# A change to a kernel

A Trainium2 kernel in raw Bass. Each change is traced through the code before it is run; then its result is given, and at the end why.

## The inputs

From the reference program:

~~~python
kernel_name = 'mk_seq_postln_d1_jaxref_r4_10acc4'
_drawn_inputs = setup_inputs
def setup_inputs(seed: int=0):
    np.random.seed(seed)
    _w = jnp.asarray
    def _L0_attn_setup():
        import jax, jax.numpy as jnp
        import numpy as np
        D_MODEL = 256
        D_STATE = 16
        D_CONV = 4
        EXPAND = 2
        D_INNER = EXPAND * D_MODEL
        DT_RANK = D_MODEL // 16
        BATCH = 4
        SEQ = 512
        key = jax.random.key(seed)
        ks = jax.random.split(key, 9)
        s = lambda k, shape, sc: jax.random.normal(k, shape, jnp.float32) * sc
        x = s(ks[0], (BATCH, SEQ, D_MODEL), 1.0)
        W_in = s(ks[1], (2 * D_INNER, D_MODEL), D_MODEL ** (-0.5))
        conv_w = s(ks[2], (D_INNER, D_CONV), D_CONV ** (-0.5))
        conv_b = s(ks[3], (D_INNER,), 0.02)
        W_xproj = s(ks[4], (DT_RANK + 2 * D_STATE, D_INNER), D_INNER ** (-0.5))
        W_dt = s(ks[5], (D_INNER, DT_RANK), DT_RANK ** (-0.5))
        b_dt = jax.random.uniform(ks[6], (D_INNER,), jnp.float32, -4.0, -1.0)
        A_log = jnp.log(jnp.tile(jnp.arange(1, D_STATE + 1, dtype=jnp.float32), (D_INNER, 1)))
        D_skip = jnp.ones((D_INNER,), jnp.float32)
        W_out = s(ks[7], (D_MODEL, D_INNER), D_INNER ** (-0.5))
        return dict(x=x, W_in=W_in, conv_w=conv_w, conv_b=conv_b, W_xproj=W_xproj, W_dt=W_dt, b_dt=b_dt, A_log=A_log, D_skip=D_skip, W_out=W_out)
    _L0_attn_in = _L0_attn_setup()
    def _L0_ffn_setup():
        import jax, jax.numpy as jnp
        import numpy as np
        DIM = 256
        HIDDEN = 768
        SCALE = 1.0 / 127.0
        def _dequant(w_int, dtype):
            return w_int.astype(dtype) * jnp.asarray(SCALE, dtype)
        key = jax.random.key(seed)
        k_x, k_g, k_u, k_d = jax.random.split(key, 4)
        x = jax.random.normal(k_x, (4, 512, DIM), dtype=jnp.float32)
        w_gate = jax.random.randint(k_g, (HIDDEN, DIM), -127, 128, dtype=jnp.int32)
        w_up = jax.random.randint(k_u, (HIDDEN, DIM), -127, 128, dtype=jnp.int32)
        w_down = jax.random.randint(k_d, (DIM, HIDDEN), -127, 128, dtype=jnp.int32)
        return {'x': x, 'w_gate': w_gate, 'w_up': w_up, 'w_down': w_down}
    _L0_ffn_in = _L0_ffn_setup()
    _d = {'L0_attn_x': _L0_attn_in['x'], 'L0_attn_W_in': _L0_attn_in['W_in'], 'L0_attn_conv_w': _L0_attn_in['conv_w'], 'L0_attn_conv_b': _L0_attn_in['conv_b'], 'L0_attn_W_xproj': _L0_attn_in['W_xproj'], 'L0_attn_W_dt': _L0_attn_in['W_dt'], 'L0_attn_b_dt': _L0_attn_in['b_dt'], 'L0_attn_A_log': _L0_attn_in['A_log'], 'L0_attn_D_skip': _L0_attn_in['D_skip'], 'L0_attn_W_out': _L0_attn_in['W_out'], 'L0_ffn_w_gate': _L0_ffn_in['w_gate'], 'L0_ffn_w_up': _L0_ffn_in['w_up'], 'L0_ffn_w_down': _L0_ffn_in['w_down']}
    _x0 = _d['L0_attn_x']
    _d['L0_attn_x'] = jax.random.normal(jax.random.fold_in(jax.random.key(seed), 1), (8, 1024, 256), dtype=_x0.dtype)
    del _x0
    return _d
def setup_inputs(seed=0):
    import zlib
    import numpy as np
    out = dict(_drawn_inputs(seed))
    spreads = {'L0_attn_D_skip': (1.0, 0.2)}
    factors = {'L0_attn_conv_b': 4.852}
    for name, (base, spread) in spreads.items():
        noise = np.random.default_rng([zlib.crc32(name.encode()), seed]).standard_normal(out[name].shape)
        drawn = base * np.exp(spread * noise) if base else spread * noise
        out[name] = jnp.asarray(drawn.astype(out[name].dtype))
    for name, factor in factors.items():
        out[name] = (out[name] * factor).astype(out[name].dtype)
    return out
~~~

## The kernel

This version passes the check below. Parts that the changes do not touch are left out, as marked.

~~~python
from contextlib import ExitStack
import concourse.bass as bass
from concourse import mybir
P = 128
T = 512
TB = T // P
TS = 32
DM = 256
DI = 512
CB = DI // P
N = 16
R = 16
KW = 4
HD = 768
HB = HD // P
DH = DM // P
EPS = 1e-5
QUADS = CB * N // 4
STEPS = CB * N
EXP_LN_SET = "natural_log_exp_and_others"
ALU = mybir.AluOpType
ACT = mybir.ActivationFunctionType
F32 = mybir.dt.float32
I32 = mybir.dt.int32
PE_SIDE = {
    (0, 0): ("xi", 0), (0, 1): ("gT", 0), (0, 2): ("xi", 1), (0, 3): ("gT", 1),
    (1, 0): ("xi", 2), (1, 1): ("gT", 2), (1, 2): ("xi", 3), (1, 3): ("gT", 3),
    (2, 0): ("z", 0), (2, 1): ("out", 0), (2, 2): ("z", 1), (2, 3): ("out", 1),
    (3, 0): ("z", 2), (3, 1): ("out", 2), (3, 2): ("z", 3), (3, 3): ("out", 3),
    (5, 1): ("x1T", 0), (5, 2): ("xproj", 0), (5, 3): ("x1T", 1),
    (6, 1): ("dt", 0), (6, 2): ("gate", 0), (6, 3): ("up", 0),
    (7, 1): ("dt", 1), (7, 2): ("gate", 1), (7, 3): ("up", 1),
    (8, 1): ("dt", 2), (8, 2): ("gate", 2), (8, 3): ("up", 2),
    (9, 1): ("dt", 3), (9, 2): ("gate", 3), (9, 3): ("up", 3),
    (10, 1): ("gate", 4), (10, 2): ("up", 4), (11, 1): ("gate", 5), (11, 2): ("up", 5),
    (12, 1): ("down", 0), (12, 3): ("down", 1), (13, 1): ("down", 2), (13, 3): ("down", 3),
}
ACT_SIDE = {
    (0, 1): ("xi", 0), (0, 2): ("gT", 0), (0, 3): ("xi", 1),
    (1, 0): ("gT", 1), (1, 1): ("xi", 2), (1, 2): ("gT", 2), (1, 3): ("xi", 3),
    (2, 0): ("gT", 3), (2, 1): ("z", 0), (2, 3): ("z", 1), (3, 1): ("z", 2), (3, 3): ("z", 3),
    (4, 0): ("silu", 0),
    (5, 2): ("x1T", 0), (5, 3): ("xproj", 0), (6, 0): ("x1T", 1),
    (6, 3): ("tanh", 0), (7, 3): ("tanh", 1), (8, 3): ("tanh", 2), (9, 3): ("tanh", 3),
    (10, 2): ("tanh", 4), (11, 2): ("tanh", 5),
    (12, 0): ("log", 0), (13, 2): ("log", 1),
}
DVE_SIDE = {
    (0, 0): [("dt_half", 1)], (0, 2): [("conv", 0, 0)], (0, 3): [("conv", 0, 1)],
    (1, 0): [("conv", 1, 0)], (1, 1): [("conv", 1, 1), ("gate_y", 3)],
    (1, 2): [("conv", 2, 0)], (1, 3): [("conv", 2, 1)],
    (2, 0): [("conv", 3, 0)], (2, 1): [("conv", 3, 1)], (2, 2): [("r1", 0)],
    (3, 0): [("r1", 1)], (3, 2): [("r1", 2)], (4, 0): [("r1", 3)], (4, 3): [("norm1", 0)],
    (5, 1): [("gate_y", 0)], (6, 2): [("xb", 0)], (7, 0): [("gs", 0)], (7, 1): [("hid", 0)],
    (7, 2): [("xb", 1)], (8, 0): [("gs", 1)], (8, 1): [("hid", 1)],
    (8, 2): [("xb", 2)], (9, 0): [("gs", 2)], (9, 1): [("gate_y", 1), ("hid", 2)],
    (9, 2): [("xb", 3)], (9, 3): [("min", 0)], (10, 0): [("gs", 3)], (10, 1): [("hid", 3)],
    (10, 3): [("gs", 4)], (11, 0): [("hid", 4)], (11, 3): [("gs", 5)], (12, 0): [("hid", 5)],
    (12, 2): [("dt_half", 0), ("min", 1)],
    (12, 3): [("r2", 0)], (13, 1): [("gate_y", 2), ("r2", 1)], (13, 3): [("r2", 2)],
    (14, 1): [("r2", 3)], (15, 0): [("norm2", 0)],
}
class Chunk:
    def __init__(self, row, half):
        self.row, self.half = row, half
    def __add__(self, d):
        return Chunk(self.row, self.half + d)
    @property
    def parity(self):
        return self.half % 2
    def count(self, per, i):
        return self.row * (2 * per) + (self.half * per + i)
    def tokens(self):
        return self.row * (2 * T) + self.half * T
def wait(eng, sem, value):
    if not isinstance(value, int) or value > 0:
        eng.wait_ge(sem, value)
def decay_bank(parity, i):
    return (i + parity) % 3
def decay_before(parity, i):
    if i >= 3:
        return i - 3
    bank = decay_bank(parity, i)
    return max(j for j in range(STEPS) if decay_bank(1 - parity, j) == bank) - STEPS
def mamba_ffn(nc, x, xT, W_inT, conv_w, conv_b, W_xT, W_dtT, b_dt, A_log, D_skip, W_outT,
              w_gT, w_uT, w_dT, out):
    ROWS = x.shape[0] // (2 * T)
    bc_dram = nc.dram_tensor("bc_scratch", [2 * N, T], F32, kind="Internal").ap()
    with ExitStack() as ctx:
        def sb(name, shape, dt=F32):
            return ctx.enter_context(nc.sbuf_tensor(name, shape, dt))
        def pb(name):
            return ctx.enter_context(nc.psum_tensor(name, [P, 512], F32))
        def sem(name):
            return ctx.enter_context(nc.semaphore(name))
# ... lines 96 to 115 left out
        xi = sb("xi", [P, 2, KW - 1 + T])
# ... lines 117 to 131 left out
        hid = sb("hid", [P, HB, T])
# ... lines 133 to 151 left out
        v_xb = sem("v_xb"); v_mn = sem("v_mn"); v_dt = sem("v_dt"); v_dtu = sem("v_dtu")
# ... lines 153 to 171 left out
        ALL_LOADED = 16 * len(loads)
        SETUP_V = 8
        block = ctx.enter_context(nc.Block())
        @block.sync
        def _(eng):
            def load_xt(k):
                eng.dma_start(xt[:, k.parity, :, :],
                              xT[:, bass.ds(k.tokens(), T)].rearrange("(a p) t -> p a t", p=P))\
                   .then_inc(l_xt[k.parity], 16)
            def spread_bc(k):
                wait(eng, a_dbl, k.count(1, 1))
                eng.dma_start(bc_dram, dbl[R:R + 2 * N, :]).then_inc(st_bc, 16)
                wait(eng, st_bc, k.count(16, 16))
                for n in range(N):
                    g, s = n // 4, n % 4
                    eng.dma_start(c_col[s:P - 3 + s:4, g, :], bc_dram[N + n, :].rearrange("(b t) -> t b", t=TS),
                                  allow_slow_non_contiguous=True).then_inc(l_c, 16)
            def load_b(g):
                src = bc_dram[4 * g:4 * g + 4, :].rearrange("(o n) t -> o n t", o=1)
                eng.dma_start(b_all[:, 4 * g:4 * g + 4, :], src.to_broadcast([P, 4, T]))\
                   .then_inc(l_b[g], 16)
            def store(k):
                wait(eng, v_o, k.count(4, 4))
                eng.dma_start(out[bass.ds(k.tokens(), T), :].rearrange("(a p) d -> p a d", p=P),
                              res[:, :, :]).then_inc(st_out, 16)
            def load_res(k):
                wait(eng, st_out, k.count(16, 0))
                eng.dma_start(res[:, :, :],
                              x[bass.ds(k.tokens(), T), :].rearrange("(a p) d -> p a d", p=P))\
                   .then_inc(l_res, 16)
            def chunk(k, tail, head, more):
                if tail:
                    load_res(k + -1)
                if head:
                    spread_bc(k + 1)
                if more:
                    if tail:
                        wait(eng, p_up, k.count(6, 0))
                    else:
                        wait(eng, p_z, k.count(4, 4))
                    load_xt(k + 2)
                if head:
                    for g in range(4):
                        wait(eng, g_dr, k.count(32, 24 + 2 * g + 2))
                        load_b(g)
                if tail:
                    store(k + -1)
            for dst, src in loads:
                eng.dma_start(dst, src).then_inc(l_w, 16)
            load_xt(Chunk(0, 0))
            load_xt(Chunk(0, 1))
            spread_bc(Chunk(0, 0))
            for g in range(4):
                load_b(g)
            for half in range(2):
                chunk(Chunk(0, half), half == 1, True, True)
            with eng.Fori(1, ROWS - 1) as row:
                for half in range(2):
                    chunk(Chunk(row, half), True, True, True)
            for half in range(2):
                chunk(Chunk(ROWS - 1, half), True, half == 0, False)
            kl = Chunk(ROWS - 1, 1)
            load_res(kl)
            store(kl)
            eng.wait_ge(st_out, 2 * ROWS * 16)
        @block.gpsimd
        def _(eng):
            def drive_unit(k, j):
                cb, n = j // 8, 2 * (j % 8)
                wait(eng, v_h, k.count(STEPS, 2 * (j - 4) + 2))
                if cb == 0 and n % 4 == 0:
                    wait(eng, l_b[n // 4], k.count(16, 16))
                if j % 16 == 0:
                    wait(eng, v_dtu, k.count(2, j // 16 + 1))
                src = dtu[:, cb, :].rearrange("p (o t) -> p o t", o=1).to_broadcast([P, 2, T])
                nc.gpsimd.tensor_tensor(drive[:, j % 4, :, :], src, b_all[:, n:n + 2, :],
                                        ALU.mult).then_inc(g_dr, 1)
            def diagonals(k, g):
                if g == 0:
                    wait(eng, l_c, k.count(16 * N, 16 * N))
                wait(eng, p_y, k.count(64, -64 + 4 * (12 + g) + 4))
                mask = of_token[:, :].rearrange("p (o t) -> p o t", o=1).to_broadcast([P, N, TS])
                col = c_col[:, g, :].rearrange("p (b o) -> p b o", o=1).to_broadcast([P, N, TS])
                nc.gpsimd.tensor_tensor(diag_c[:, g, :, :], mask, col, ALU.mult).then_inc(g_dc, 1)
            def inverse_std(k, norm):
                wait(eng, (v_s1, v_s2)[norm], k.count(8, 8))
                nc.gpsimd.tensor_tensor(var[:, norm, :], mv[:, norm, :, 1], eps[:, :], ALU.add)\
                  .then_inc(g_n[norm], 1)
                eng.wait_ge(g_n[norm], k.count(2, 1))
                nc.gpsimd.tensor_tensor(rstd[:, norm, :], var[:, norm, :], half_neg[:, :], ALU.pow)\
                  .then_inc(g_n[norm], 1)
            def chunk(k, tail, head):
                for q in range(QUADS):
                    drive_unit(k, 2 * q)
                    drive_unit(k, 2 * q + 1)
                    if q in (0, 1):
                        diagonals(k, q + 2)
                    if q == 4 and tail:
                        inverse_std(k + -1, 0)
                    if q == 14 and tail:
                        inverse_std(k + -1, 1)
                    if q in (14, 15) and head:
                        diagonals(k + 1, q - 14)
            nc.gpsimd.memset(ident[:, :], 0.0).then_inc(g_set, 1)
            nc.gpsimd.memset(half_neg[:, :], -0.5).then_inc(g_set, 1)
            nc.gpsimd.memset(eps[:, :], EPS).then_inc(g_set, 1)
            nc.gpsimd.memset(of_token[:, :], 1.0).then_inc(g_set, 1)
# ... lines 279 to 282 left out
            for base, sign in ((0, 1), (3, -1)):
                nc.gpsimd.affine_select(out=of_token[:, :], in_=of_token[:, :], compare_op=ALU.is_ge,
                                        fill=0.0, base=base, pattern=[[-4 * sign, TS]],
                                        channel_multiplier=sign).then_inc(g_set, 1)
                eng.wait_ge(g_set, 6 if sign > 0 else 7)
            diagonals(Chunk(0, 0), 0)
            diagonals(Chunk(0, 0), 1)
            for half in range(2):
                chunk(Chunk(0, half), half == 1, True)
            with eng.Fori(1, ROWS - 1) as row:
                for half in range(2):
                    chunk(Chunk(row, half), True, True)
            for half in range(2):
                chunk(Chunk(ROWS - 1, half), True, half == 0)
            inverse_std(Chunk(ROWS - 1, 1), 0)
            inverse_std(Chunk(ROWS - 1, 1), 1)
        @block.scalar
        def _(eng):
            act = nc.scalar.activation
            def decay_step(k, i):
                cb, n = i // N, i % N
                wait(eng, v_h, k.count(STEPS, decay_before(k.parity, i) + 1))
                if i % 32 == 0:
                    wait(eng, v_dt, k.count(2, i // 32 + 1))
                act(decay[decay_bank(k.parity, i)][:, :], dt[:, cb, :], ACT.Exp,
                    scale=a_neg[:, cb, n:n + 1]).then_inc(a_da, 1)
            def evacuate(k, g):
                wait(eng, p_t, k.count(64, g + 1))
                wait(eng, p_y, k.count(64, g - 3))
                act(hT[:, g % 4, :], tp[g % 2][:, :], ACT.Copy).then_inc(a_ev, 1)
            def copy_xi(k, cb):
                wait(eng, p_xi, k.count(4, cb + 1))
                if cb >= 2:
                    wait(eng, v_conv, k.count(24, 6 * (cb - 1)))
                else:
                    wait(eng, v_dt, k.count(2, 0))
                act(xi[:, cb % 2, KW - 1:], bx[:, :], ACT.Copy).then_inc(a_xi, 1)
            def copy_z(k, tb):
                wait(eng, p_z, k.count(4, tb + 1))
                wait(eng, v_yg, k.count(4, 0))
                act(sz[:, tb, :], bx[:, :], ACT.Copy).then_inc(a_z, 1)
            def silu_u(k):
                wait(eng, v_conv, k.count(24, 24))
                wait(eng, p_y, k.count(64, -64))
                act(u[:, k.parity, :, :], acc[:, :, :], ACT.Silu).then_inc(a_u, 1)
            def silu_z(k):
                eng.wait_ge(a_z, k.count(4, 4))
                act(sz[:, :, :], sz[:, :, :], ACT.Silu).then_inc(a_sz, 1)
            def copy_dbl(k):
                wait(eng, p_x, k.count(1, 1))
                wait(eng, st_bc, k.count(16, 0))
                act(dbl[:, :], bx[0:R + 2 * N, :], ACT.Copy).then_inc(a_dbl, 1)
            def softplus_log(k, half):
                tmp = xi[:, :, 0:T]
                wait(eng, v_mn, k.count(2, half + 1))
                act(tmp, tmp, ACT.Exp).then_inc(a_e, 1)
                eng.wait_ge(a_e, k.count(2, half + 1))
                act(tmp, tmp, ACT.Ln, bias=1.0).then_inc(a_ln, 1)
            def copy_gT(k, cb):
                wait(eng, p_gT, k.count(4, cb + 1))
                act(hid[:, cb, :], by[:, :], ACT.Copy).then_inc(a_gT, 1)
            def copy_x1T(k, dh):
                wait(eng, p_x1T, k.count(2, dh + 1))
                act(xt[:, (k.parity + 1) % 2, dh, :], by[:, :], ACT.Copy).then_inc(a_x1T, 1)
            def tanh_gate(k, m):
                wait(eng, p_gate, k.count(6, m + 1))
                act(hid[:, m, :], bx[:, :], ACT.Tanh, scale=0.5).then_inc(a_th, 1)
            def side(k, q, j, tail, head):
                what, i = ACT_SIDE.get((q, j), (None, 0))
                if what == "xi" and head:
                    copy_xi(k + 1, i)
                if what == "z":
                    copy_z(k, i)
                if what == "silu":
                    if head:
                        silu_u(k + 1)
                    silu_z(k)
                if what == "xproj" and head:
                    copy_dbl(k + 1)
                if what == "log" and head:
                    if i == 0:
                        nc.scalar.preload_act_table_set(EXP_LN_SET)
                    softplus_log(k + 1, i)
                if what == "gT" and tail:
                    copy_gT(k + -1, i)
                if what == "x1T" and tail:
                    copy_x1T(k + -1, i)
                if what == "tanh" and tail:
                    tanh_gate(k + -1, i)
            def chunk(k, tail, head, first=False):
                for q in range(QUADS):
                    for j in range(4):
                        i = 4 * q + 2 + j
                        if i < STEPS:
                            decay_step(k, i)
                        elif head:
                            decay_step(k + 1, i - STEPS)
                        if q >= 1:
                            evacuate(k, 4 * (q - 1) + j)
                        elif not first:
                            evacuate(k + -1, 60 + j)
                        side(k, q, j, tail, head)
# ... lines 385 to 414 left out
        def _(eng):
            tt, ts, stt = nc.vector.tensor_tensor, nc.vector.tensor_scalar, nc.vector.scalar_tensor_tensor
            def scan(k, i):
                q = i // 4
                wait(eng, a_da, k.count(STEPS, i + 1))
                if i % 2 == 0:
                    wait(eng, g_dr, k.count(32, i // 2 + 1))
                if i % 4 == 0:
                    wait(eng, p_t, k.count(64, 4 * (q - 1)))
                start = 0.0
                if k.parity:
                    start = state[:, i:i + 1]
                    if i == 0:
                        eng.wait_ge(v_st, k.count(QUADS // 2, QUADS // 2))
                elif i % 4 == 0 and q >= 2:
                    eng.wait_ge(v_st, k.count(QUADS // 2, q - 1))
                nc.vector.tensor_tensor_scan(h[:, q % 2, :, i % 4], decay[decay_bank(k.parity, i)][:, :],
                                             drive[:, (i // 2) % 4, i % 2, :], start, ALU.mult, ALU.add)\
                  .then_inc(v_h, 1)
            def save_state(k, q):
                eng.wait_ge(v_h, k.count(STEPS, 4 * q + 4))
                nc.vector.tensor_copy(state[:, 4 * q:4 * q + 4], h[:, q % 2, T - 1, :]).then_inc(v_st, 1)
            def gate_y(k, cb):
                wait(eng, p_y, k.count(64, 16 * (cb + 1)))
                if cb == 0:
                    wait(eng, a_sz, k.count(1, 1))
                    wait(eng, p_gT, k.count(4, 0))
                cols = slice(cb * P, (cb + 1) * P)
                tt(yg[:, :, cols], yb[:, :].rearrange("p (a c) -> p a c", c=P), sz[:, :, cols], ALU.mult)\
                    .then_inc(v_yg, 1)
            def conv(k, cb, part):
                s = cb % 2
                done = 6 * cb
                if part == 0:
                    wait(eng, v_conv, k.count(24, done))
                    wait(eng, v_dtu, k.count(2, 0))
                    if k.parity:
                        nc.vector.tensor_copy(xi[:, s, 0:KW - 1], hist[:, cb, :]).then_inc(v_conv, 1)
                    else:
                        nc.vector.memset(xi[:, s, 0:KW - 1], 0.0).then_inc(v_conv, 1)
                    wait(eng, a_xi, k.count(4, cb + 1))
                    wait(eng, a_u, k.count(1, 0))
# ... lines 457 to 468 left out
            def add_bias(k, cb):
                wait(eng, p_dt, k.count(4, cb + 1))
                if cb == 0:
                    wait(eng, a_u, k.count(1, 1))
                ts(acc[:, cb, :], bx[:, :], bdt[:, cb:cb + 1], None, ALU.add).then_inc(v_xb, 1)
            def clamp(k, half):
                eng.wait_ge(v_xb, k.count(4, 2 * half + 2))
                if half == 1:
                    eng.wait_ge(v_dt, k.count(2, 1))
                else:
                    eng.wait_ge(v_conv, k.count(24, 24))
                ts(xi[:, :, 0:T], acc[:, 2 * half:2 * half + 2, :], 40.0, None, ALU.min).then_inc(v_mn, 1)
            def dt_half(k, half):
                two = slice(2 * half, 2 * half + 2)
                wait(eng, a_ln, k.count(2, half + 1))
                wait(eng, a_da, k.count(STEPS, -STEPS + 32 * (half + 1)))
                tt(dt[:, two, :], acc[:, two, :], xi[:, :, 0:T], ALU.max).then_inc(v_dt, 1)
                eng.wait_ge(v_dt, k.count(2, half + 1))
                wait(eng, a_u, k.count(1, 1))
                wait(eng, g_dr, k.count(32, -32 + 16 * (half + 1)))
                tt(dtu[:, two, :], dt[:, two, :], u[:, k.parity, two, :], ALU.mult).then_inc(v_dtu, 1)
            def add_and_stats(k, tb, norm, ready, bank, done, stat):
                wait(eng, ready, k.count(4, tb + 1))
                if norm == 0 and tb == 0:
                    wait(eng, l_res, k.count(16, 16))
                tt(res[:, tb, :], bank[:, 0:DM], res[:, tb, :], ALU.add).then_inc(done, 1)
                eng.wait_ge(done, k.count(4, tb + 1))
                nc.vector.bn_stats(stats[:, norm, tb, :], res[:, tb, :]).then_inc(stat, 1)
                eng.wait_ge(stat, k.count(8, 2 * tb + 1))
                nc.vector.memset(spare[:, :], 0.0)
                nc.vector.bn_aggr(mv[:, norm, tb, :], stats[:, norm, tb, :]).then_inc(stat, 1)
            def normalise(k, norm, done):
                wait(eng, g_n[norm], k.count(2, 2))
                for tb in range(TB):
                    ts(res[:, tb, :], res[:, tb, :], mv[:, norm, tb, 0:1], rstd[:, norm, tb:tb + 1],
                       ALU.subtract, ALU.mult).then_inc(done, 1)
            def gate_silu(k, m):
                wait(eng, a_th, k.count(6, m + 1))
                stt(hid[:, m, :], hid[:, m, :], 1.0, bx[:, :], ALU.add, ALU.mult).then_inc(v_gs, 1)
            def hidden(k, m):
                wait(eng, p_up, k.count(6, m + 1))
                eng.wait_ge(v_gs, k.count(6, m + 1))
                tt(hid[:, m, :], by[:, :], hid[:, m, :], ALU.mult).then_inc(v_hid, 1)
            def side(k, q, j, tail, head, first):
                for what, i, *part in DVE_SIDE.get((q, j), []):
                    if what == "dt_half":
                        if i == 1:
                            dt_half(k, 1)
                        elif head:
                            dt_half(k + 1, 0)
                    if what == "conv" and head:
                        conv(k + 1, i, part[0])
                    if what == "gate_y":
                        if i < 3:
                            gate_y(k, i)
                        elif not first:
                            gate_y(k + -1, 3)
                    if what == "xb" and head:
                        add_bias(k + 1, i)
                    if what == "min" and head:
                        clamp(k + 1, i)
                    if what == "r1" and tail:
                        add_and_stats(k + -1, i, 0, p_out, by, v_r1, v_s1)
                    if what == "norm1" and tail:
                        normalise(k + -1, 0, v_x1)
                    if what == "gs" and tail:
                        gate_silu(k + -1, i)
                    if what == "hid" and tail:
                        hidden(k + -1, i)
                    if what == "r2" and tail:
                        add_and_stats(k + -1, i, 1, p_down, (by, bx)[i % 2], v_r2, v_s2)
                    if what == "norm2" and tail:
                        normalise(k + -1, 1, v_o)
            def chunk(k, tail, head, first=False):
                for q in range(QUADS):
                    for j in range(4):
                        scan(k, 4 * q + j)
                        side(k, q, j, tail, head, first)
                    if not k.parity:
                        save_state(k, q)
            eng.wait_ge(l_w, ALL_LOADED)
            for w, s in ((w_g, 1.0 / 127.0), (w_u, 1.0 / 127.0)):
                ts(w[:, :, :], w[:, :, :].bitcast(I32), s, None, ALU.mult).then_inc(v_set, 1)
            ts(w_d[:, :, :], w_d[:, :, :].bitcast(I32), 1.0 / 127.0, 0.5, ALU.mult, ALU.mult)\
                .then_inc(v_set, 1)
            eng.wait_ge(g_set, 5)
            for cb in range(CB):
                ts(diag_d[:, cb, :], ident[:, :], dsk[:, cb:cb + 1], None, ALU.mult).then_inc(v_set, 1)
            eng.wait_ge(a_set, 1)
            ts(a_neg[:, :, :], a_neg[:, :, :], -1.0, None, ALU.mult).then_inc(v_set, 1)
            k0 = Chunk(0, 0)
            for cb in range(CB):
                conv(k0, cb, 0)
                conv(k0, cb, 1)
            for cb in range(CB):
                add_bias(k0, cb)
            clamp(k0, 0)
            dt_half(k0, 0)
            clamp(k0, 1)
            for half in range(2):
                chunk(Chunk(0, half), half == 1, True, half == 0)
            with eng.Fori(1, ROWS - 1) as row:
                for half in range(2):
                    chunk(Chunk(row, half), True, True)
            for half in range(2):
                chunk(Chunk(ROWS - 1, half), True, half == 0)
            kl = Chunk(ROWS - 1, 1)
            gate_y(kl, 3)
            for tb in range(TB):
                add_and_stats(kl, tb, 0, p_out, by, v_r1, v_s1)
            normalise(kl, 0, v_x1)
            for m in range(HB):
                gate_silu(kl, m)
                hidden(kl, m)
# ... lines 583 to 586 left out
        def _(eng):
# ... lines 588 to 598 left out
            def skip_term(k, cb):
                wait(eng, v_yg, k.count(4, cb))
                wait(eng, a_u, k.count(1, 1))
                for tb in range(TB):
                    mm(yb[:, tb * P:(tb + 1) * P], u[:, k.parity, cb, tb * P:(tb + 1) * P],
                       diag_d[:, cb, :], start=tb == 0, stop=False, skip_group_check=True)
# ... lines 605 to 616 left out
            def product(bank, pairs, done):
                for i, (lhsT, rhs) in enumerate(pairs):
                    last = mm(bank, lhsT, rhs, start=i == 0, stop=i == len(pairs) - 1)
                last.then_inc(done, 1)
            def in_xi(k, cb, tail_before):
                if cb == 0:
                    wait(eng, l_xt[k.parity], k.row * 16 + (k.half // 2 + 1) * 16)
                    if tail_before:
                        wait(eng, v_r2, k.count(4, -8))
                    else:
                        wait(eng, v_xb, k.count(4, 0))
                else:
                    wait(eng, a_xi, k.count(4, cb))
                product(bx[:, :], [(w_in[:, d, cb * P:(cb + 1) * P], xt[:, k.parity, d, :])
                                   for d in range(DH)], p_xi)
            def in_z(k, tb, head):
                if tb == 0 and head:
                    wait(eng, a_xi, k.count(4, 8))
                if tb == 0 and not head:
                    wait(eng, v_r2, k.count(4, -4))
                if tb > 0:
                    wait(eng, a_z, k.count(4, tb))
                product(bx[:, :], [(xt[:, k.parity, d, tb * P:(tb + 1) * P], w_in[:, d, DI:2 * DI])
                                   for d in range(DH)], p_z)
            def x_proj(k, z_before):
                wait(eng, a_z, z_before)
                wait(eng, a_xi, k.count(4, 4))
                wait(eng, a_u, k.count(1, 1))
                product(bx[0:R + 2 * N, :], [(w_x[:, c, :], u[:, k.parity, c, :]) for c in range(CB)], p_x)
            def dt_proj(k, cb, tail):
                if cb == 0:
                    wait(eng, a_dbl, k.count(1, 1))
                else:
                    wait(eng, v_xb, k.count(4, cb))
                    if tail:
                        wait(eng, v_gs, (k + -2).count(6, cb))
                product(bx[:, :], [(w_dt[:, cb * P:(cb + 1) * P], dbl[0:R, :])], p_dt)
            def turn_gated(k, cb):
                wait(eng, v_yg, k.count(4, cb + 1))
                if cb == 0:
                    wait(eng, v_r2, k.count(4, -1))
                else:
                    wait(eng, a_gT, k.count(4, cb))
                for tb in range(TB):
                    last = nc.tensor.transpose(by[:, tb * P:(tb + 1) * P],
                                               yg[:, tb, cb * P:(cb + 1) * P], ident[:, :])
                last.then_inc(p_gT, 1)
            def out_proj(k, tb):
                if tb == 0:
                    wait(eng, a_gT, k.count(4, 4))
                else:
                    wait(eng, v_r1, k.count(4, tb))
                product(by[:, 0:DM], [(hid[:, c, tb * P:(tb + 1) * P], w_out[:, c, :])
                                      for c in range(CB)], p_out)
            def turn_x1(k, dh):
                if dh == 0:
                    wait(eng, v_x1, k.count(4, 4))
                else:
                    wait(eng, a_x1T, k.count(2, 1))
                for tb in range(TB):
                    last = nc.tensor.transpose(by[:, tb * P:(tb + 1) * P],
                                               res[:, tb, dh * P:(dh + 1) * P], ident[:, :])
                last.then_inc(p_x1T, 1)
            def gate_up(k, m, weight, bank, done):
                x1 = xt[:, (k.parity + 1) % 2, :, :]
                product(bank[:, :], [(weight[:, d, m * P:(m + 1) * P], x1[:, d, :])
                                     for d in range(DH)], done)
            def gate(k, m, dt_between, before):
                if m == 0:
                    wait(eng, a_x1T, k.count(2, 2))
                if dt_between and m < CB:
                    wait(eng, v_xb, (k + 2).count(4, m + 1))
                elif m > 0:
                    wait(eng, v_gs, k.count(6, m))
                else:
                    wait(eng, *before)
                gate_up(k, m, w_g, bx, p_gate)
            def up(k, m):
                if m == 0:
                    wait(eng, a_x1T, k.count(2, 2))
                else:
                    wait(eng, v_hid, k.count(6, m))
                gate_up(k, m, w_u, by, p_up)
            def down(k, tb):
                if tb < 2:
                    wait(eng, v_hid, k.count(6, 6))
                else:
                    wait(eng, v_r2, k.count(4, tb - 1))
                product((by, bx)[tb % 2][:, 0:DM], [(hid[:, m, tb * P:(tb + 1) * P], w_d[:, m, :])
                                                    for m in range(HB)], p_down)
            def side(k, q, j, tail, head, tail_before):
                what, i = PE_SIDE.get((q, j), (None, 0))
                if what == "xi" and head:
                    in_xi(k + 1, i, tail_before)
                if what == "z":
                    in_z(k, i, head)
                if what == "xproj" and head:
                    x_proj(k + 1, k.count(4, 4))
                if what == "dt" and head:
                    dt_proj(k + 1, i, tail)
                if what == "gT" and tail:
                    turn_gated(k + -1, i)
                if what == "out" and tail:
                    out_proj(k + -1, i)
                if what == "x1T" and tail:
                    turn_x1(k + -1, i)
                if what == "gate" and tail:
                    gate(k + -1, i, head, (a_z, k.count(4, 4)))
                if what == "up" and tail:
                    up(k + -1, i)
                if what == "down" and tail:
                    down(k + -1, i)
            def chunk(k, tail, head, first=False, second=False):
                for q in range(QUADS):
                    for j in range(4):
                        g = 4 * (q - 1) + j
                        if g >= 0:
                            transposes(k, g)
                        elif not first:
                            transposes(k + -1, 64 + g)
                        side(k, q, j, tail, head, not (first or second))
                        if g >= 1:
                            sum_states(k, g - 1)
                        elif not first:
                            sum_states(k + -1, 63 + g)
            eng.wait_ge(l_w, ALL_LOADED)
            eng.wait_ge(g_set, 5)
            eng.wait_ge(v_set, SETUP_V)
            k0 = Chunk(0, 0)
            for cb in range(CB):
                in_xi(k0, cb, False)
            x_proj(k0, 0)
            for cb in range(CB):
                dt_proj(k0, cb, False)
            for half in range(2):
                chunk(Chunk(0, half), half == 1, True, half == 0, half == 1)
            with eng.Fori(1, ROWS - 1) as row:
                for half in range(2):
                    chunk(Chunk(row, half), True, True)
            for half in range(2):
# ... lines 757 to 763 left out
                turn_gated(kl, cb)
            for tb in range(TB):
                out_proj(kl, tb)
            for dh in range(DH):
                turn_x1(kl, dh)
            for m in range(HB):
                gate(kl, m, False, (v_r2, kl.count(4, 0)))
                up(kl, m)
            for tb in range(TB):
                down(kl, tb)
def kernel(L0_attn_x, L0_attn_W_in, L0_attn_conv_w, L0_attn_conv_b, L0_attn_W_xproj, L0_attn_W_dt,
           L0_attn_b_dt, L0_attn_A_log, L0_attn_D_skip, L0_attn_W_out, L0_ffn_w_gate, L0_ffn_w_up,
           L0_ffn_w_down):
# ... lines 777 to 779 left out
    def columns(v):
        return np.asarray(v).reshape(-1, P).T
# ... lines 782 to 790 left out
    args = [nc.dram_tensor(k, v.shape, mybir.dt.from_np(v.dtype), kind="ExternalInput").ap()
            for k, v in arrays.items()]
    out = nc.dram_tensor("out", x.shape, F32, kind="ExternalOutput").ap()
# ... lines 794 to 797 left out
~~~

## The check

Each version is built for the chip and then run in the instruction-level simulator with its race detector on. The run must end, and the outputs must be finite and agree with the reference within bounds. A version can fail by a data race, a semaphore race, a deadlock, NaN or inf, wrong values, a read of memory that it has not written, or a refusal by the build. The simulator fills memory that was never written with NaN and refuses most reads of bytes that still belong to an earlier tile. The race detector takes semaphore waits and drains, with what follows from them, as order. Queue order serves between TensorE's matmuls and transposes, except in the row-tile case below; on another engine it does not order a compute instruction's write after an earlier compute instruction's read, whatever the distance. It also counts as data races, when nothing orders them, two engines on one PSUM bank and 32-partition quadrant, reads included; two matmuls from different row tiles of one tiling mode into one bank and quadrant; and two Pool instructions in which different Q7 cores both read or both write the same 16 partitions, the cores being counted from each operand's start partition. A wait on an engine's compute instruction covers its earlier compute instructions. Most reads of SBUF or PSUM bytes last written under another tensor's name are refused, padding included.

## Change 1, to the kernel above

~~~diff
--- before.py
+++ after.py
@@ -23,42 +23,42 @@
 F32 = mybir.dt.float32
 I32 = mybir.dt.int32
 PE_SIDE = {
-    (0, 0): ("xi", 0), (0, 1): ("gT", 0), (0, 2): ("xi", 1), (0, 3): ("gT", 1),
-    (1, 0): ("xi", 2), (1, 1): ("gT", 2), (1, 2): ("xi", 3), (1, 3): ("gT", 3),
-    (2, 0): ("z", 0), (2, 1): ("out", 0), (2, 2): ("z", 1), (2, 3): ("out", 1),
-    (3, 0): ("z", 2), (3, 1): ("out", 2), (3, 2): ("z", 3), (3, 3): ("out", 3),
-    (5, 1): ("x1T", 0), (5, 2): ("xproj", 0), (5, 3): ("x1T", 1),
-    (6, 1): ("dt", 0), (6, 2): ("gate", 0), (6, 3): ("up", 0),
-    (7, 1): ("dt", 1), (7, 2): ("gate", 1), (7, 3): ("up", 1),
-    (8, 1): ("dt", 2), (8, 2): ("gate", 2), (8, 3): ("up", 2),
-    (9, 1): ("dt", 3), (9, 2): ("gate", 3), (9, 3): ("up", 3),
-    (10, 1): ("gate", 4), (10, 2): ("up", 4), (11, 1): ("gate", 5), (11, 2): ("up", 5),
-    (12, 1): ("down", 0), (12, 3): ("down", 1), (13, 1): ("down", 2), (13, 3): ("down", 3),
+    (0, 0): [("xi", 0)], (0, 1): [("gT", 0)], (0, 2): [("xi", 1)], (0, 3): [("gT", 1)],
+    (1, 0): [("xi", 2)], (1, 1): [("gT", 2)], (1, 2): [("xi", 3)], (1, 3): [("gT", 3)],
+    (2, 0): [("z", 0)], (2, 1): [("out", 0)], (2, 3): [("z", 1)],
+    (3, 0): [("out", 1)], (3, 1): [("z", 2)], (3, 3): [("z", 3)],
+    (4, 0): [("out", 2)], (4, 2): [("out", 3)], (5, 1): [("xproj", 0)],
+    (5, 3): [("x1T", 0)], (6, 0): [("dt", 0)], (6, 1): [("dt", 1), ("x1T", 1)],
+    (6, 2): [("dt", 2)], (6, 3): [("dt", 3)],
+    (7, 1): [("gate", 0)], (7, 3): [("up", 0)], (8, 1): [("gate", 1)], (8, 3): [("up", 1)],
+    (9, 1): [("gate", 2)], (9, 3): [("up", 2)], (10, 1): [("gate", 3)], (10, 3): [("up", 3)],
+    (11, 1): [("gate", 4)], (11, 3): [("up", 4)], (12, 1): [("gate", 5)], (12, 3): [("up", 5)],
+    (13, 2): [("down", 0)], (14, 0): [("down", 1)], (14, 2): [("down", 2)], (15, 1): [("down", 3)],
 }
 ACT_SIDE = {
-    (0, 1): ("xi", 0), (0, 2): ("gT", 0), (0, 3): ("xi", 1),
-    (1, 0): ("gT", 1), (1, 1): ("xi", 2), (1, 2): ("gT", 2), (1, 3): ("xi", 3),
-    (2, 0): ("gT", 3), (2, 1): ("z", 0), (2, 3): ("z", 1), (3, 1): ("z", 2), (3, 3): ("z", 3),
-    (4, 0): ("silu", 0),
-    (5, 2): ("x1T", 0), (5, 3): ("xproj", 0), (6, 0): ("x1T", 1),
-    (6, 3): ("tanh", 0), (7, 3): ("tanh", 1), (8, 3): ("tanh", 2), (9, 3): ("tanh", 3),
-    (10, 2): ("tanh", 4), (11, 2): ("tanh", 5),
-    (12, 0): ("log", 0), (13, 2): ("log", 1),
+    (0, 1): [("xi", 0)], (0, 2): [("gT", 0)], (0, 3): [("xi", 1)],
+    (1, 0): [("gT", 1)], (1, 1): [("xi", 2)], (1, 2): [("gT", 2)], (1, 3): [("xi", 3)],
+    (2, 0): [("gT", 3)], (2, 1): [("z", 0)], (3, 0): [("z", 1)], (3, 2): [("z", 2)],
+    (4, 0): [("z", 3), ("silu", 0)],
+    (5, 2): [("xproj", 0)], (6, 0): [("x1T", 0)], (6, 2): [("x1T", 1)],
+    (7, 2): [("tanh", 0)], (8, 2): [("tanh", 1)], (9, 2): [("tanh", 2)], (10, 2): [("tanh", 3)],
+    (11, 2): [("tanh", 4)], (12, 2): [("tanh", 5)],
+    (13, 0): [("log", 0)], (14, 2): [("log", 1)],
 }
 DVE_SIDE = {
     (0, 0): [("dt_half", 1)], (0, 2): [("conv", 0, 0)], (0, 3): [("conv", 0, 1)],
-    (1, 0): [("conv", 1, 0)], (1, 1): [("conv", 1, 1), ("gate_y", 3)],
+    (1, 0): [("norm2", 0), ("conv", 1, 0)],
+    (1, 1): [("conv", 1, 1), ("gate_y", 3)],
     (1, 2): [("conv", 2, 0)], (1, 3): [("conv", 2, 1)],
-    (2, 0): [("conv", 3, 0)], (2, 1): [("conv", 3, 1)], (2, 2): [("r1", 0)],
-    (3, 0): [("r1", 1)], (3, 2): [("r1", 2)], (4, 0): [("r1", 3)], (4, 3): [("norm1", 0)],
-    (5, 1): [("gate_y", 0)], (6, 2): [("xb", 0)], (7, 0): [("gs", 0)], (7, 1): [("hid", 0)],
-    (7, 2): [("xb", 1)], (8, 0): [("gs", 1)], (8, 1): [("hid", 1)],
-    (8, 2): [("xb", 2)], (9, 0): [("gs", 2)], (9, 1): [("gate_y", 1), ("hid", 2)],
-    (9, 2): [("xb", 3)], (9, 3): [("min", 0)], (10, 0): [("gs", 3)], (10, 1): [("hid", 3)],
-    (10, 3): [("gs", 4)], (11, 0): [("hid", 4)], (11, 3): [("gs", 5)], (12, 0): [("hid", 5)],
-    (12, 2): [("dt_half", 0), ("min", 1)],
-    (12, 3): [("r2", 0)], (13, 1): [("gate_y", 2), ("r2", 1)], (13, 3): [("r2", 2)],
-    (14, 1): [("r2", 3)], (15, 0): [("norm2", 0)],
+    (2, 0): [("conv", 3, 0)], (2, 1): [("conv", 3, 1)], (2, 3): [("r1", 0)],
+    (3, 1): [("r1", 1)], (4, 1): [("r1", 2)], (4, 3): [("r1", 3)], (5, 0): [("norm1", 0)],
+    (5, 1): [("gate_y", 0)], (6, 1): [("xb", 0)], (6, 2): [("xb", 1)],
+    (6, 3): [("xb", 2)], (7, 0): [("xb", 3)], (7, 1): [("min", 0)],
+    (7, 3): [("gs", 0)], (8, 1): [("hid", 0)], (8, 3): [("gs", 1)], (9, 1): [("gate_y", 1), ("hid", 1)],
+    (9, 3): [("gs", 2)], (10, 1): [("hid", 2)], (10, 3): [("gs", 3)], (11, 1): [("hid", 3)],
+    (11, 3): [("gs", 4)], (12, 1): [("hid", 4)], (12, 3): [("gs", 5)], (13, 1): [("hid", 5), ("gate_y", 2)],
+    (13, 3): [("dt_half", 0), ("min", 1)],
+    (14, 0): [("r2", 0)], (14, 2): [("r2", 1)], (15, 0): [("r2", 2)], (15, 2): [("r2", 3)],
 }
 class Chunk:
     def __init__(self, row, half):
@@ -199,7 +199,9 @@
                 eng.dma_start(res[:, :, :],
                               x[bass.ds(k.tokens(), T), :].rearrange("(a p) d -> p a d", p=P))\
                    .then_inc(l_res, 16)
-            def chunk(k, tail, head, more):
+            def chunk(k, tail, head, more, late=True):
+                if late:
+                    store(k + -2)
                 if tail:
                     load_res(k + -1)
                 if head:
@@ -214,8 +216,6 @@
                     for g in range(4):
                         wait(eng, g_dr, k.count(32, 24 + 2 * g + 2))
                         load_b(g)
-                if tail:
-                    store(k + -1)
             for dst, src in loads:
                 eng.dma_start(dst, src).then_inc(l_w, 16)
             load_xt(Chunk(0, 0))
@@ -224,13 +224,14 @@
             for g in range(4):
                 load_b(g)
             for half in range(2):
-                chunk(Chunk(0, half), half == 1, True, True)
+                chunk(Chunk(0, half), half == 1, True, True, False)
             with eng.Fori(1, ROWS - 1) as row:
                 for half in range(2):
                     chunk(Chunk(row, half), True, True, True)
             for half in range(2):
                 chunk(Chunk(ROWS - 1, half), True, half == 0, False)
             kl = Chunk(ROWS - 1, 1)
+            store(kl + -1)
             load_res(kl)
             store(kl)
             eng.wait_ge(st_out, 2 * ROWS * 16)
@@ -260,16 +261,16 @@
                 eng.wait_ge(g_n[norm], k.count(2, 1))
                 nc.gpsimd.tensor_tensor(rstd[:, norm, :], var[:, norm, :], half_neg[:, :], ALU.pow)\
                   .then_inc(g_n[norm], 1)
-            def chunk(k, tail, head):
+            def chunk(k, tail, head, late=True):
                 for q in range(QUADS):
                     drive_unit(k, 2 * q)
                     drive_unit(k, 2 * q + 1)
+                    if q == 1 and late:
+                        inverse_std(k + -2, 1)
+                    if q == 4 and tail:
+                        inverse_std(k + -1, 0)
                     if q in (0, 1):
                         diagonals(k, q + 2)
-                    if q == 4 and tail:
-                        inverse_std(k + -1, 0)
-                    if q == 14 and tail:
-                        inverse_std(k + -1, 1)
                     if q in (14, 15) and head:
                         diagonals(k + 1, q - 14)
             nc.gpsimd.memset(ident[:, :], 0.0).then_inc(g_set, 1)
@@ -288,12 +289,13 @@
             diagonals(Chunk(0, 0), 0)
             diagonals(Chunk(0, 0), 1)
             for half in range(2):
-                chunk(Chunk(0, half), half == 1, True)
+                chunk(Chunk(0, half), half == 1, True, False)
             with eng.Fori(1, ROWS - 1) as row:
                 for half in range(2):
                     chunk(Chunk(row, half), True, True)
             for half in range(2):
                 chunk(Chunk(ROWS - 1, half), True, half == 0)
+            inverse_std(Chunk(ROWS - 1, 0), 1)
             inverse_std(Chunk(ROWS - 1, 1), 0)
             inverse_std(Chunk(ROWS - 1, 1), 1)
         @block.scalar
@@ -348,27 +350,27 @@
                 wait(eng, p_gate, k.count(6, m + 1))
                 act(hid[:, m, :], bx[:, :], ACT.Tanh, scale=0.5).then_inc(a_th, 1)
             def side(k, q, j, tail, head):
-                what, i = ACT_SIDE.get((q, j), (None, 0))
-                if what == "xi" and head:
-                    copy_xi(k + 1, i)
-                if what == "z":
-                    copy_z(k, i)
-                if what == "silu":
-                    if head:
-                        silu_u(k + 1)
-                    silu_z(k)
-                if what == "xproj" and head:
-                    copy_dbl(k + 1)
-                if what == "log" and head:
-                    if i == 0:
-                        nc.scalar.preload_act_table_set(EXP_LN_SET)
-                    softplus_log(k + 1, i)
-                if what == "gT" and tail:
-                    copy_gT(k + -1, i)
-                if what == "x1T" and tail:
-                    copy_x1T(k + -1, i)
-                if what == "tanh" and tail:
-                    tanh_gate(k + -1, i)
+                for what, i in ACT_SIDE.get((q, j), []):
+                    if what == "xi" and head:
+                        copy_xi(k + 1, i)
+                    if what == "z":
+                        copy_z(k, i)
+                    if what == "silu":
+                        if head:
+                            silu_u(k + 1)
+                        silu_z(k)
+                    if what == "xproj" and head:
+                        copy_dbl(k + 1)
+                    if what == "log" and head:
+                        if i == 0:
+                            nc.scalar.preload_act_table_set(EXP_LN_SET)
+                        softplus_log(k + 1, i)
+                    if what == "gT" and tail:
+                        copy_gT(k + -1, i)
+                    if what == "x1T" and tail:
+                        copy_x1T(k + -1, i)
+                    if what == "tanh" and tail:
+                        tanh_gate(k + -1, i)
             def chunk(k, tail, head, first=False):
                 for q in range(QUADS):
                     for j in range(4):
@@ -509,7 +511,7 @@
                 wait(eng, p_up, k.count(6, m + 1))
                 eng.wait_ge(v_gs, k.count(6, m + 1))
                 tt(hid[:, m, :], by[:, :], hid[:, m, :], ALU.mult).then_inc(v_hid, 1)
-            def side(k, q, j, tail, head, first):
+            def side(k, q, j, tail, head, first, late):
                 for what, i, *part in DVE_SIDE.get((q, j), []):
                     if what == "dt_half":
                         if i == 1:
@@ -537,13 +539,13 @@
                         hidden(k + -1, i)
                     if what == "r2" and tail:
                         add_and_stats(k + -1, i, 1, p_down, (by, bx)[i % 2], v_r2, v_s2)
-                    if what == "norm2" and tail:
-                        normalise(k + -1, 1, v_o)
-            def chunk(k, tail, head, first=False):
+                    if what == "norm2" and late:
+                        normalise(k + -2, 1, v_o)
+            def chunk(k, tail, head, first=False, late=True):
                 for q in range(QUADS):
                     for j in range(4):
                         scan(k, 4 * q + j)
-                        side(k, q, j, tail, head, first)
+                        side(k, q, j, tail, head, first, late)
                     if not k.parity:
                         save_state(k, q)
             eng.wait_ge(l_w, ALL_LOADED)
@@ -566,13 +568,14 @@
             dt_half(k0, 0)
             clamp(k0, 1)
             for half in range(2):
-                chunk(Chunk(0, half), half == 1, True, half == 0)
+                chunk(Chunk(0, half), half == 1, True, half == 0, False)
             with eng.Fori(1, ROWS - 1) as row:
                 for half in range(2):
                     chunk(Chunk(row, half), True, True)
             for half in range(2):
                 chunk(Chunk(ROWS - 1, half), True, half == 0)
             kl = Chunk(ROWS - 1, 1)
+            normalise(kl + -1, 1, v_o)
             gate_y(kl, 3)
             for tb in range(TB):
                 add_and_stats(kl, tb, 0, p_out, by, v_r1, v_s1)
@@ -643,13 +646,11 @@
                 wait(eng, a_xi, k.count(4, 4))
                 wait(eng, a_u, k.count(1, 1))
                 product(bx[0:R + 2 * N, :], [(w_x[:, c, :], u[:, k.parity, c, :]) for c in range(CB)], p_x)
-            def dt_proj(k, cb, tail):
+            def dt_proj(k, cb):
                 if cb == 0:
                     wait(eng, a_dbl, k.count(1, 1))
                 else:
                     wait(eng, v_xb, k.count(4, cb))
-                    if tail:
-                        wait(eng, v_gs, (k + -2).count(6, cb))
                 product(bx[:, :], [(w_dt[:, cb * P:(cb + 1) * P], dbl[0:R, :])], p_dt)
             def turn_gated(k, cb):
                 wait(eng, v_yg, k.count(4, cb + 1))
@@ -681,15 +682,12 @@
                 x1 = xt[:, (k.parity + 1) % 2, :, :]
                 product(bank[:, :], [(weight[:, d, m * P:(m + 1) * P], x1[:, d, :])
                                      for d in range(DH)], done)
-            def gate(k, m, dt_between, before):
+            def gate(k, m, before):
                 if m == 0:
                     wait(eng, a_x1T, k.count(2, 2))
-                if dt_between and m < CB:
-                    wait(eng, v_xb, (k + 2).count(4, m + 1))
-                elif m > 0:
+                    wait(eng, *before)
+                else:
                     wait(eng, v_gs, k.count(6, m))
-                else:
-                    wait(eng, *before)
                 gate_up(k, m, w_g, bx, p_gate)
             def up(k, m):
                 if m == 0:
@@ -705,27 +703,27 @@
                 product((by, bx)[tb % 2][:, 0:DM], [(hid[:, m, tb * P:(tb + 1) * P], w_d[:, m, :])
                                                     for m in range(HB)], p_down)
             def side(k, q, j, tail, head, tail_before):
-                what, i = PE_SIDE.get((q, j), (None, 0))
-                if what == "xi" and head:
-                    in_xi(k + 1, i, tail_before)
-                if what == "z":
-                    in_z(k, i, head)
-                if what == "xproj" and head:
-                    x_proj(k + 1, k.count(4, 4))
-                if what == "dt" and head:
-                    dt_proj(k + 1, i, tail)
-                if what == "gT" and tail:
-                    turn_gated(k + -1, i)
-                if what == "out" and tail:
-                    out_proj(k + -1, i)
-                if what == "x1T" and tail:
-                    turn_x1(k + -1, i)
-                if what == "gate" and tail:
-                    gate(k + -1, i, head, (a_z, k.count(4, 4)))
-                if what == "up" and tail:
-                    up(k + -1, i)
-                if what == "down" and tail:
-                    down(k + -1, i)
+                for what, i in PE_SIDE.get((q, j), []):
+                    if what == "xi" and head:
+                        in_xi(k + 1, i, tail_before)
+                    if what == "z":
+                        in_z(k, i, head)
+                    if what == "xproj" and head:
+                        x_proj(k + 1, k.count(4, 4))
+                    if what == "dt" and head:
+                        dt_proj(k + 1, i)
+                    if what == "gT" and tail:
+                        turn_gated(k + -1, i)
+                    if what == "out" and tail:
+                        out_proj(k + -1, i)
+                    if what == "x1T" and tail:
+                        turn_x1(k + -1, i)
+                    if what == "gate" and tail:
+                        gate(k + -1, i, (v_xb, (k + 1).count(4, 4)) if head else (a_z, k.count(4, 4)))
+                    if what == "up" and tail:
+                        up(k + -1, i)
+                    if what == "down" and tail:
+                        down(k + -1, i)
             def chunk(k, tail, head, first=False, second=False):
                 for q in range(QUADS):
                     for j in range(4):
@@ -747,7 +745,7 @@
                 in_xi(k0, cb, False)
             x_proj(k0, 0)
             for cb in range(CB):
-                dt_proj(k0, cb, False)
+                dt_proj(k0, cb)
             for half in range(2):
                 chunk(Chunk(0, half), half == 1, True, half == 0, half == 1)
             with eng.Fori(1, ROWS - 1) as row:
@@ -767,7 +765,7 @@
             for dh in range(DH):
                 turn_x1(kl, dh)
             for m in range(HB):
-                gate(kl, m, False, (v_r2, kl.count(4, 0)))
+                gate(kl, m, (v_r2, kl.count(4, 0)))
                 up(kl, m)
             for tb in range(TB):
                 down(kl, tb)
~~~

### Trace

**Step 1. Hunks in order.**
- The side tables become lists for PE and ACT. Order on banks `bx` and `by` changes: the four `dt` products come before all gates, `x1T`, gate/up and `down` come later, and `norm2` moves to (1,0).
- Sync: `store(k + -2)` heads a chunk under `late`; the old `store(k + -1)` goes; `store(kl + -1)` joins the epilogue. Touches `res`, `st_out`, `l_res`.
- Pool: `inverse_std(k + -2, 1)` at q==1, ahead of `diagonals`; an epilogue call is added. Touches `mv`, `var`, `rstd`, `g_n[1]`.
- ACT `side` loops over a list.
- DVE: `normalise(k + -2, 1, v_o)`, plus one in the epilogue.
- PE: `dt_proj` loses its `v_gs` wait; `gate` takes `before` for m==0, else `v_gs`.

Slots below are s = 4q+j; P, A and D stand for PE, ACT and DVE sides.

**Step 2. What the backbone allows.** `decay_step` at A-slot s computes i = s+2 and, for i from 3 to 63, waits for `v_h` ≥ i-2, so scans through s-1. Scan s needs the decay of A-slot s-2; at j=0 it also needs `p_t` 4(q-1), transposes through PE slot s-1, issued before side P(s-1). `evacuate` at A-slot s needs the transpose of PE slot s; the sum at PE slot s handles g = s-5. So a side may safely wait on a side of an equal or earlier slot. The bodies of `transposes` and `sum_states` are left out, and the diff does not touch them.

**Step 3. Does bank `bx` keep a wait between each reader and the next writer?** Middle chunk k:
- xi at P0,2,4,6, read at A1,3,5,7, with `a_xi` between. P0 waits `v_r2` (k+1).count(4,-8) = 4(k-1), which is r2(k-2) ending at D62 of chunk k-1.
- z at P8,11,13,15; A9,12,14,16; the `a_z` waits are met by A9, A12, A14.
- xproj at P21 waits `a_z` 4k+4 (A16) and `a_u` (A16, after z 3 in the same slot). `copy_dbl` is A22.
- dt at P24..27: dt0 waits `a_dbl` (A22), dt1..3 wait `v_xb` from D25,26,27; the last read is D28.
- gate0 at P29 waits `(v_xb, (k + 1).count(4, 4))`, D28. Gates 1..5 at P33..49 wait `v_gs` from D31..47.
- down1 at P56 waits `v_hid` 6, and `hidden` waits `v_gs`; down3 at P61 waits `v_r2` 2 (D58).

The removed `v_gs` wait in `dt_proj` guarded a gate between dt products. No gate lies there now, so nothing is left unguarded.

**Step 4. Same for `by`.** gT at P1,3,5,7, A2,4,6,8; out0 at P9 waits `a_gT` 4 (A8). r1 is at D11,13,17,19; out1..3 at P12,16,18 wait D11,13,17. x1T0 at P23 waits `v_x1` 4 (D20), later than r1 3. x1T1 at P25 waits `a_x1T` (A24). up0 at P31 waits `a_x1T` 2 (A26); up1..5 at P35..51 wait `v_hid` from D33..49. down0 at P54 waits `v_hid` 6 (D53); down2 at P58 waits `v_r2` 1 (D56). The next gT waits 4(k-1)-1, which covers r2(k-2,2). `by` is protected throughout.

**Step 5. Can the dense slots 24..28 deadlock?** P25 waits D25; D25 (`xb` 0) waits P24, and scan 25 needs A23. A24 (x1T0) waits P23. P26 waits D26, which waits dt1 in P25; P27 waits D27, which waits P26. Scan 28 waits for transposes through PE slot 27, issued ahead of P27. No loop closes.

**Step 6. `res` now lives into the next chunk. Is it overwritten early?** Chunk k: D4 normalises k-2, `store(k + -2)` waits `v_o` (k-2).count(4,4), `load_res(k + -1)` waits `st_out` 16(k-1), and r1(k-1,0) at D11 waits `l_res` 16k. Sync reaches these before `spread_bc`, so D11 is not held by `a_dbl`. At k=1 no store has run and the `st_out` value is 0. At k=2 the store is chunk 0: tokens row·1024-1024 with row=1 is 0. The last chunk 15 stores 13, then the epilogue stores 14, loads 15, stores 15. Each store has one load wait before the next.

**Step 7. `mv`, `var`, `rstd` across the longer life.** DVE queue order does not order a write after an earlier read, so is `mv[:, 1]`, read by `normalise(k-2,1)` at D4, ordered before `bn_aggr` of r2(k-1) at D56? The chain is `v_o`, store, `st_out`, load, `l_res`, awaited at D11. It is ordered. Pool's own read of `mv` precedes `g_n[1]`, awaited at D4. Pool rewrites `rstd[:, 1]` only after the next `v_s2`, raised later than D4 on DVE. `res` written by r2 is covered for D4 by `v_s2` to `g_n[1]`.

**Step 8. Could Pool block?** At q==1 it has issued units 2 and 3, so scan 4 ahead of D4 can run; `v_s2` for k-2 was complete in the previous chunk. `diagonals(k,3)` then waits for the sum at PE slot 4, which does not need D4. At q==4 `inverse_std(k-1,0)` waits D19, needing scans through 19, and units 8 and 9 are issued. D20 (`norm1`) follows scan 20, whose unit 10 comes after. All of it advances.

**Step 9. `xi`, `acc`, `dt` and `hid`.** clamp 0 at D29 waits `v_xb` 2 and `v_conv` 24. log 0 at A52 feeds D55; clamp 1 there waits `v_dt` 1. log 1 at A58 feeds `dt_half` 1 at D0 of the next chunk, and `copy_xi` at A1 waits `v_dt`. The decay for the next chunk at A62 waits `v_dt` from D55. Tanh m on `hid` waits `p_gate`, which covers `out_proj`; the next `copy_gT` waits `p_gT`, which covers `down`. D53 puts `hid` 5 before `gate_y` 2: P51 and sum 47 at slot 52 are both reachable.

**Step 10. `xt` and Sync.** x1T overwrites `xt[k.parity]` after `p_x1T`, which covers z at P15. `load_xt(k+2)` waits `p_up` 6k, up5 at P51, after every gate. `load_b` then waits `g_dr` up to unit 31, and Pool needs it only in the next chunk. `c_col` is rewritten after A22, which implies scans through 21 and so Pool past q==1.

**Step 11. Start and end.** Positional flags: chunk 0 and 1 get `late=False` on Sync, Pool and DVE. Normalisations of 0..13 fall in chunks 2..15; 14 in the epilogue, with Pool's `inverse_std(Chunk(ROWS-1,0),1)` first among its last three. In the last chunk gate0 uses `a_z`, and in the epilogue `v_r2` kl.count(4,0). DVE's tail after `hidden(kl, m)` is left out and unchanged.

**Step 12. Weighing.** No fault surfaced. The riskiest access is the load of `res` for k-1 against the late normalisation of k-2; `wait(eng, st_out, k.count(16, 0))`, behind `store`'s `v_o` wait, closes it. The remaining doubt lies in unseen bodies. The forecast is a pass.

Verdict before the run: it passes the check (chance of passing: 88 in 100).

### Result

The version passed the check.

## Why change 1 passed

A near version deadlocked:

~~~text
DeadlockException: Deadlock detected!
simulate(): machine quiescent with 43 timeline(s) still parked — deadlock:
  core 0 I-147: parked on SemWait { wait: SyncWait { sync_type: semaphore, id: 154, ant_name: Some("g_dr"), wait_mode: sem_ge_imm, wait_value: Some(64), wait_reg: None }, receive_overhead_ns: 0 }
  core 0 I-1759: parked on SemWait { wait: SyncWait { sync_type: semaphore, id: 136, ant_name: Some("v_h"), wait_mode: sem_ge_imm, wait_value: Some(125), wait_reg: None }, receive_overhead_ns: 8 }
[cut]
~~~

From that version to this one (the hunks that bear on the fault; 9 others are left out):

~~~diff
--- before.py
+++ after.py
@@ -48,5 +48,6 @@
 DVE_SIDE = {
     (0, 0): [("dt_half", 1)], (0, 2): [("conv", 0, 0)], (0, 3): [("conv", 0, 1)],
-    (1, 0): [("conv", 1, 0)], (1, 1): [("conv", 1, 1), ("gate_y", 3)],
+    (1, 0): [("norm2", 0), ("conv", 1, 0)],
+    (1, 1): [("conv", 1, 1), ("gate_y", 3)],
     (1, 2): [("conv", 2, 0)], (1, 3): [("conv", 2, 1)],
     (2, 0): [("conv", 3, 0)], (2, 1): [("conv", 3, 1)], (2, 3): [("r1", 0)],
@@ -59,5 +60,4 @@
     (13, 3): [("dt_half", 0), ("min", 1)],
     (14, 0): [("r2", 0)], (14, 2): [("r2", 1)], (15, 0): [("r2", 2)], (15, 2): [("r2", 3)],
-    (15, 3): [("norm2", 0)],
 }
 class Chunk:
@@ -261,14 +262,14 @@
                 nc.gpsimd.tensor_tensor(rstd[:, norm, :], var[:, norm, :], half_neg[:, :], ALU.pow)\
                   .then_inc(g_n[norm], 1)
-            def chunk(k, tail, head):
+            def chunk(k, tail, head, late=True):
                 for q in range(QUADS):
                     drive_unit(k, 2 * q)
                     drive_unit(k, 2 * q + 1)
+                    if q == 1 and late:
+                        inverse_std(k + -2, 1)
+                    if q == 4 and tail:
+                        inverse_std(k + -1, 0)
                     if q in (0, 1):
                         diagonals(k, q + 2)
-                    if q == 4 and tail:
-                        inverse_std(k + -1, 0)
-                    if q == 14 and tail:
-                        inverse_std(k + -1, 1)
                     if q in (14, 15) and head:
                         diagonals(k + 1, q - 14)
@@ -538,11 +540,11 @@
                     if what == "r2" and tail:
                         add_and_stats(k + -1, i, 1, p_down, (by, bx)[i % 2], v_r2, v_s2)
-                    if what == "norm2" and tail:
-                        normalise(k + -1, 1, v_o)
-            def chunk(k, tail, head, first=False):
+                    if what == "norm2" and late:
+                        normalise(k + -2, 1, v_o)
+            def chunk(k, tail, head, first=False, late=True):
                 for q in range(QUADS):
                     for j in range(4):
                         scan(k, 4 * q + j)
-                        side(k, q, j, tail, head, first)
+                        side(k, q, j, tail, head, first, late)
                     if not k.parity:
                         save_state(k, q)
~~~

The easiest place to break is Pool's in-order queue: `inverse_std` waits for second-norm statistics that DVE produces between scans, and scans need drive units from that same queue. The code decides this.

In the near version `if q == 14 and tail:` calls `inverse_std(k + -1, 1)` after units 28 and 29. It waits for all eight `v_s2` increments, but `(15, 0): [("r2", 2)], (15, 2): [("r2", 3)]` come after scans 60 and 62, which need units 30 and 31. Pool issues those only afterwards, so the cycle is certain in chunk 1, the first with a tail.

The message fits: `v_h` ≥ 125 is `decay_step` 63 of chunk 1 (64 + 60 + 1), so scan 60 has not run. `g_dr` ≥ 64 asks for unit 31; I-147 is likely Sync's last `load_b`. Pool's own wait is not in the printed part.

The passing version holds by `if q == 1 and late:` with `inverse_std(k + -2, 1)`. Those statistics belong to the previous chunk's DVE stream, whose drive units Pool has already issued. `("norm2", 0)` at (1, 0) follows scan 4, which needs unit 2, and units 0 to 3 precede the call. The original kernel kept `q == 14` safe with `r2` 3 at (14, 1): scan 57 needs only unit 28.

On a chip. No chip run of this version is shown, and a pass in the simulator leaves that open.

The trace in hindsight. Step 8 decided it: with units 2 and 3 issued before the q==1 call, scan 4 can run, and the `v_s2` wait for k-2 looks back to the previous chunk. It applied the same test at q==4, where scan 19 needs unit 9, already issued. That is exactly the test the near version fails at q==14. The closing step called the reload of `res` the riskiest access; that is sound, but the near run broke on the Pool cycle instead. The pass settles, for the simulator, the doubt left about the unseen `transposes` and `sum_states` in step 2 and the left-out DVE tail in step 11.

To carry over. When statistics move to later slots of a software-pipelined schedule, check that the in-order engine waiting for them has already issued every drive unit needed by the scans ahead of them; otherwise move the wait past those units or into a later chunk, or the statistics back to an earlier slot.
